# A change to a kernel

A Trainium2 kernel in Tile. Each change is traced through the code before it is run; then its result is given, and at the end why.

## The inputs

The reference program's inputs, by name, type and shape:

~~~text
x: float32 [32, 512, 64]
adj: float32 [512, 512]
L0_gnn_weight_self: float32 [64, 64]
L0_gnn_weight_neighbor: float32 [64, 64]
L0_gnn_bias: float32 [64]
L1_gnn_net_params: float32 [8192]
L2_gnn_W: float32 [64, 64]
L2_gnn_a: float32 [128]
L3_gnn_Wh: float32 [8, 64, 128]
L3_gnn_bh: float32 [8, 128]
L3_gnn_W_out: float32 [1024, 64]
L3_gnn_b_out: float32 [64]
~~~

## The kernel

This version passes the check below. Parts that the changes do not touch are left out, as marked.

~~~python
from contextlib import ExitStack
import concourse.bass as bass
import concourse.tile as tile
from concourse import mybir
from concourse.masks import make_identity
from concourse._compat import with_exitstack
F32 = mybir.dt.float32
AF = mybir.ActivationFunctionType
OP = mybir.AluOpType
AX = mybir.AxisListType
PSUM = bass.MemoryType.PSUM
P = 128
LN_EPS = 1e-5
GAT_NEG = -9000000000000000.0
FLOW_NEG = -1e16
BIG = 3.0e38
@with_exitstack
def fast_form(
    ctx: ExitStack,
    tc: tile.TileContext,
    x: bass.AP,
    adj: bass.AP,
# ... lines 23 to 34 left out
):
    nc = tc.nc
    B, N, F = x.shape
    C = N // P
    H, _, D = w_heads.shape
    G = min(8, B)
    NG = B // G
    F2 = 2 * F
    Q = P // 32
    const = ctx.enter_context(tc.tile_pool(name="const", bufs=1))
    xpool = ctx.enter_context(tc.tile_pool(name="xpool", bufs=1))
    tiny = ctx.enter_context(tc.tile_pool(name="tiny", bufs=4))
    ident = const.tile([P, P], F32, name="ident")
    make_identity(nc, ident)
    eps = const.tile([P, 1], F32, name="eps")
    nc.vector.memset(eps, LN_EPS)
    warm = tiny.tile([P, 1], F32, name="warm")
    nc.scalar.activation(warm, eps, AF.Sqrt)
    early = ctx.enter_context(tc.tile_pool(name="early", bufs=1))
    setup_ctx = ExitStack()
    setup = setup_ctx.enter_context(tc.tile_pool(name="setup", bufs=1))
    adj_p = setup.tile([P, C, C, P], F32, name="adj_p")
    adj_raw = setup.tile([P, C, N], F32, name="adj_raw", tag="raw")
    xs = [xpool.tile([P, G, C, F], F32, name=f"x{g}") for g in range(NG)]
    def load_x(g, k, step):
        nc.sync.dma_start(
            xs[g][:, k : k + step],
            x[g * G + k : g * G + k + step].rearrange("b (p c) f -> p b c f", c=C),
        )
# ... lines 64 to 66 left out
    def load_blockdiag(src, name):
        t = setup.tile([P, F2], F32, name=name)
        nc.vector.memset(t, 0.0)
        for k in range(2):
            nc.gpsimd.dma_start(t[k * F : (k + 1) * F, k * F : (k + 1) * F], src)
        return t
    ws2 = load_blockdiag(w_self, "ws2")
# ... lines 74 to 77 left out
    def load_row(src, name):
        t = setup.tile([P, F], F32, name=name)
        nc.gpsimd.dma_start(
            t, bass.AP(tensor=src.tensor, offset=src.offset, ap=[[0, P], [1, F]])
        )
        return t
    bias0_b = load_row(bias0, "bias0_b")
    a12 = const.tile([P, 2], F32, name="a12")
    b_out2 = const.tile([P, 1], F32, name="b_out2")
    wh_sb = const.tile([P, H, D], F32, name="wh_sb")
    for k in range(2):
        rows = slice(k * F, (k + 1) * F)
        nc.gpsimd.dma_start(a12[rows, :], a_gat.rearrange("(o f) -> f o", f=F))
        nc.gpsimd.dma_start(b_out2[rows, :], b_out.rearrange("(f o) -> f o", o=1))
        nc.sync.dma_start(wh_sb[rows], w_heads.rearrange("h f d -> f h d"))
    for k in range(4, G, 2):
# ... lines 94 to 96 left out
    wo_sb = const.tile([P, H, F], F32, name="wo_sb")
    nc.sync.dma_start(wo_sb, w_out.rearrange("(h d) f -> d h f", d=D))
    bh_raw = setup.tile([H, D], F32, name="bh_raw")
    nc.gpsimd.dma_start(bh_raw, b_heads)
    wgv = setup.tile([P, F + 1], F32, name="wgv")
    bh = const.tile([P, H], F32, name="bh")
    m2 = const.tile([P, H, F], F32, name="m2")
    bh01 = const.tile([P, H], F32, name="bh01")
    wa1 = setup.tile([P, P], F32, name="wa1")
    adj_t_ctx = ExitStack()
    adj_t_pool = adj_t_ctx.enter_context(tc.tile_pool(name="adjt", bufs=1))
    adj_t = adj_t_pool.tile([P, C, N], F32, name="adj_t")
    adj_f = adj_p.rearrange("p c k q -> p c (k q)")
    flow_neg = const.tile([P, C, N], F32, name="flow_neg")
    BC = B * C
    least = const.tile([P, BC + 1], F32, name="least")
    sound = const.tile([P, 2 + 2 * C], F32, name="sound")
    unsound = const.tile([1, 1], F32, name="unsound")
    least_out = const.tile([P, B // 2], F32, name="least_out")
    E_MAX = 5.0
    def masks():
        nc.vector.tensor_scalar(flow_neg, adj_f, 0.0, FLOW_NEG, op0=OP.is_equal, op1=OP.mult)
    root_d = const.tile([P, C], F32, name="root_d")
    urow = const.tile([P, N], F32, name="urow")
    def scales():
        own = tiny.tile([P, C], F32, name="own_edge")
# ... lines 123 to 130 left out
        root = tiny.tile([P, C], F32, name="root")
# ... lines 132 to 146 left out
    def judge_rows(c):
# ... lines 148 to 152 left out
        )
        nc.vector.tensor_tensor(t, t, adj_f[:, c], OP.subtract)
        nc.vector.scalar_tensor_tensor(t, t, -1.0, t, op0=OP.mult, op1=OP.max)
        nc.vector.scalar_tensor_tensor(
# ... lines 157 to 164 left out
    def halves(k):
        return slice(k * F, (k + 1) * F)
    def row_pair(name):
        return pairs_of[0].tile([P, 2, N], F32, name=name, tag="row")
    acc_of, pairs_of = [], []
    def acc(name, shape):
        return acc_of[0].tile(shape, F32, name=name, tag=acc_of[1])
    def judge():
        own = tiny.tile([P, 1], F32, name="own")
        nc.vector.tensor_reduce(own, sound, AX.X, OP.min)
        ps = acc("own_ps", [1, P])
        nc.tensor.transpose(ps, own, ident)
        nc.vector.tensor_reduce(unsound, ps, AX.X, OP.min)
        nc.vector.tensor_scalar(unsound, unsound, 0.0, None, op0=OP.is_equal)
    def order_adj():
        for c in range(C):
            (nc.vector.tensor_copy if c % 2 == 0 else nc.scalar.copy)(
                adj_p[:, c], adj_raw[:, c].rearrange("p (q k) -> p k q", k=C)
            )
    def transpose_adj(ps):
        for k in range(C):
            pt = ps.tile([P, N], F32, name="pt", tag="ps")
            for c in range(C):
                nc.tensor.transpose(pt[:, c * P : (c + 1) * P], adj_p[:, c, k, :], ident)
            nc.scalar.copy(adj_t[:, k, :], pt)
    def gat_weights():
# ... lines 191 to 196 left out
        wa = setup.tile([P, 2], F32, name="wa")
# ... lines 198 to 200 left out
        size = tiny.tile([P, 2], F32, name="size")
# ... lines 202 to 208 left out
    def flow_weights():
        whT = pairs_of[0].tile([P, H, 2, F], F32, name="whT", tag="row")
# ... lines 211 to 233 left out
    def pair_transpose(ps_pool, sb_tile, h, tag, evac, ps_tag="ps"):
        pt = ps_pool.tile([P, N], F32, name=f"{tag}_ps", tag=ps_tag)
        for c in range(C):
            nc.tensor.transpose(pt[:, c * P : (c + 1) * P], h[:, c], ident)
        t = sb_tile(tag)
        evac(t, pt)
        return t
    LATE = 7
    ROOM = 6
    tops = [const.tile([P, 32], F32, name=f"top{i}") for i in range(2)]
    for t in tops:
        nc.gpsimd.memset(t, 0.0)
    ones = const.tile([P, 32], F32, name="ones32")
    nc.gpsimd.memset(ones, 1.0)
    class Pair:
        def begin(self):
            self.p = {}
            self.top = tops[0]
            tops.append(tops.pop(0))
        def features(self, step):
            pass
        def make_hx(self):
            pass
        def make_g(self):
            pass
        def make_gs(self):
            pass
        def judge_product(self):
            pass
        def make_v(self):
            pass
        def y_pe(self):
            pass
        def y_act(self):
            pass
        def y_dve(self):
            pass
        def back(self):
            pass
        def back_dve(self):
            pass
        def back_pool(self):
            pass
        def store(self):
            pass
        def scores(self, r):
            g, x = self.terms()
            ps = ps_s.tile([P, 2, N], F32, name="s_ps", tag="s")
            self.s_ps[r] = ps
            for k in range(2):
                nc.tensor.matmul(
                    ps[:, k], lhsT=g[halves(k), r * P : (r + 1) * P], rhs=x[halves(k), :],
                    start=True, stop=True,
                )
        def maxima(self, r):
            if r == 0:
                self.begin()
            ps = self.s_ps.pop(r)
            self.p[r] = pbuf.tile([P, 2, N], F32, name="p_att")
            for k in range(2):
                at = k * C + r
                nc.vector.tensor_tensor_reduce(
                    out=self.p[r][:, k], in0=ps[:, k], in1=flow_neg[:, r], scale=-1.0,
                    scalar=BIG, op0=OP.add, op1=OP.min, accum_out=self.top[:, at : at + 1],
                )
        def spread_out(self):
            t = tiny.tile([P, 32], F32, name="top_t")
            nc.vector.transpose(t, self.top)
            self.top_row = dram.tile([2 * C, P], F32, name="top_row")
            for q in range(Q):
                nc.sync.dma_start(
                    self.top_row[:, q * 32 : (q + 1) * 32], t[q * 32 : q * 32 + 2 * C, :]
                )
        def spread_in(self):
            self.topb = wk.tile([P, 2, N], F32, name="topb")
            nc.sync.dma_start(
                self.topb.rearrange("p k n -> p (k n)"),
                self.top_row.rearrange("(o r) p -> o (r p)", o=1).to_broadcast([P, 2 * N]),
            )
        def shift(self, r):
            nc.gpsimd.tensor_tensor(self.p[r], self.p[r], self.topb, OP.subtract)
        def exps(self, r):
            to = self.p[r]
            if r % 2:
                to = self.joined = ps_s.tile([P, 2, N], F32, name="e_ps", tag="s")
            nc.scalar.activation(to, self.p[r], AF.Exp, scale=-1.0)
        def join(self, r):
            nc.vector.tensor_tensor(self.p[r], self.joined, self.p[r - 1], OP.add)
        def values(self, j):
            if j == 0:
                self.av = ps_v.tile([P, N], F32, name="av")
            for k in range(2):
                nc.tensor.matmul(
                    self.av[halves(k), :],
                    lhsT=self.v(k, j) if j % 2 else self.less_next(k, j),
                    rhs=self.p[j][:, k],
                    start=(j == 0), stop=(j == C - 1),
                )
        def totals(self):
            ps = ps_m.tile([P, N], F32, name="tot_ps", tag="m")
            for e in range(2):
                for k in range(2):
                    q = (2 * k + e) * 32
                    nc.tensor.matmul(
                        ps[q : q + 32, :], lhsT=ones, rhs=self.p[2 * e + 1][:, k],
                        start=True, stop=True,
                    )
            self.tot = wk.tile([P, N], F32, name="tot", bufs=1)
            self.parts = tiny.tile([P, 2, 8], F32, name="parts")
            nc.scalar.copy(self.tot, ps)
        def totals_out(self, e, queue):
            rows = self.tot.rearrange("(k e r) n -> k e r n", k=2, e=2)
            queue.dma_start(
                self.parts[:, e], rows[:, e, 0].rearrange("k (g i) -> k g i", i=8)
            )
        def recips(self):
            self.rec = tiny.tile([P, 8], F32, name="rec_flow")
            nc.vector.tensor_reduce(
                self.rec, self.parts.rearrange("p e i -> p i e"), AX.X, OP.add
            )
            nc.vector.reciprocal(self.rec, self.rec)
        def recips_out(self):
            self.rec_row = dram.tile([2, N], F32, name="rec_row")
            nc.sync.dma_start(
                self.rec_row.rearrange("k (g i) -> (k g) i", i=8), self.rec
            )
        def recips_in(self):
            self.recb = wk.tile([P, N], F32, name="recb")
            for k in range(2):
                nc.sync.dma_start(
                    self.recb[halves(k), :], self.rec_row[k : k + 1, :].to_broadcast([F, N])
                )
        def normalize(self):
            self.o = wk.tile([P, N], F32, name="o_att")
            nc.vector.tensor_tensor(self.o, self.av, self.recb, OP.mult)
    class Heads(Pair):
# ... lines 370 to 374 left out
        def __init__(self, b, i):
            self.b, self.i = b, i
            self.s_ps = {}
        def features(self, step):
            b = self.b
            if self.i:
                return
            mean, rstd = (t[:, b % 2] for t in flow_stats[b // 2])
            if step == 0:
                less = tiny.tile([P, C], F32, name="less")
                nc.scalar.mul(less, mean, -1.0)
                h = Heads.hn[b] = early.tile([P, C, F], F32, name="hn3", bufs=5)
                for c in range(C):
                    nc.scalar.activation(
                        h[:, c], xs[b // G][:, b % G, c], AF.Relu, bias=less[:, c : c + 1],
                        scale=1.0,
                    )
            elif step == 1:
                h = Heads.hn[b]
                for c in range(C):
                    nc.scalar.mul(h[:, c], h[:, c], rstd[:, c : c + 1])
            elif step == 2:
                h = Heads.hn[b]
                hs = Heads.hs[b] = early.tile([P, C, 2, F], F32, name="hs3", bufs=2)
                for c in range(C):
                    nc.scalar.mul(
                        hs[:, c], h[:, c, None].to_broadcast([P, 2, F]), root_d[:, c : c + 1]
                    )
                d = Heads.hd[b] = early.tile([P, C // 2, F], F32, name="hd3", bufs=5)
                nc.gpsimd.tensor_tensor(d, h[:, 0::2], h[:, 1::2], OP.subtract)
            else:
                nc.vector.tensor_reduce(
                    least[:, b * C : (b + 1) * C], Heads.hn[b], AX.X, OP.max
                )
        def make_hx(self):
            if self.i == 0:
                Heads.hx[self.b] = pair_transpose(
                    acc_of[0], lambda n: early.tile([P, N], F32, name=n, bufs=4),
                    Heads.hs.pop(self.b), "hx", nc.scalar.copy, acc_of[1],
                )
        def make_g(self):
# ... lines 416 to 432 left out
            for k in range(2):
                u = self.pair[k]
                u.g = early.tile([P, N], F32, name="g", bufs=3)
                nc.scalar.copy(u.g, pss[k])
        def y_pe(self):
            self.y = []
            for k in range(2):
                ps = ps_m.tile([P, N], F32, name="y_ps", tag="m")
                nc.tensor.matmul(
                    ps, lhsT=wh_sb[halves(k), 2 * self.i + k, :], rhs=self.o[halves(k), :],
                    start=True, stop=True,
                )
                self.y.append(ps)
        def y_act(self):
            self.cat = row_pair("cat")
            for k in range(2):
                h = 2 * self.i + k
                nc.scalar.activation(
                    self.cat[:, k], self.y[k], AF.Identity, bias=bh01[:, h : h + 1], scale=0.01
                )
                Heads.cat[self.b, h] = self.cat[:, k]
        def y_dve(self):
            for k in range(2):
                h = 2 * self.i + k
                nc.vector.scalar_tensor_tensor(
                    self.cat[:, k], self.y[k], bh[:, h : h + 1], self.cat[:, k],
                    op0=OP.add, op1=OP.max,
                )
        def terms(self):
            return self.g, self.x
        def v(self, k, j):
            return self.hnv[:, j, :]
        def less_next(self, k, j):
            return self.hdv[:, j // 2]
    class Out(Pair):
        def __init__(self, b):
            self.b = b
            self.s_ps = {}
        def product(self, h):
            if h == 0:
                self.gps = ps_g.tile([P, N], F32, name="gT_ps")
            for k in range(2):
                nc.tensor.matmul(
                    self.gps[halves(k), :], lhsT=wo_sb[:, h, :],
                    rhs=Heads.cat.pop((self.b + k, h)),
                    start=(h == 0), stop=(h == H - 1),
                )
        def keep_product(self):
            self.gT = wk.tile([P, N], F32, name="gT", bufs=LATE + 1)
            nc.scalar.copy(self.gT, self.gps)
        def make_v(self):
            ps = ps_m.tile([P, C, P], F32, name="gV_ps", tag="m")
            for c in range(C):
                nc.tensor.transpose(ps[:, c], self.gT[:, c * P : (c + 1) * P], ident)
            self.gV = wk.tile([P, C, P], F32, name="gV", bufs=1)
            nc.scalar.copy(self.gV, ps)
            self.gD = wk.tile([P, C // 2, P], F32, name="gD", bufs=1)
            nc.vector.tensor_tensor(
                self.gD, ps[:, 0::2], self.gV[:, 1::2], OP.subtract
            )
        def make_gs(self):
            self.gs = wk.tile([P, N], F32, name="gs")
            nc.gpsimd.tensor_tensor(self.gs, self.gT, urow, OP.mult)
        def judge_product(self):
            nc.vector.tensor_reduce(
                least_out[:, self.b // 2 : self.b // 2 + 1], self.gT, AX.X, OP.min,
                apply_absolute_value=True,
            )
        def terms(self):
            return self.gs, self.gs
        def v(self, k, j):
            return self.gV[:, j, halves(k)]
        def less_next(self, k, j):
            return self.gD[:, j // 2, halves(k)]
        def y_act(self):
            nc.scalar.activation(self.o, self.o, AF.Identity, bias=b_out2, scale=1.0)
        def back(self):
            self.ps = ps_m.tile([P, C, 2, F], F32, name="back_ps", tag="m")
            for c in range(C):
                nc.tensor.transpose(self.ps[:, c], self.o[:, c * P : (c + 1) * P], ident)
            y = row_pair("y")
            self.y, self.w = (
                y[:, k].rearrange("p (c k f) -> p c k f", k=2, c=C) for k in range(2)
            )
            nc.scalar.activation(self.w, self.ps, AF.Copy, bias=-1.0, scale=0.01)
        def back_dve(self):
            nc.vector.scalar_tensor_tensor(
                self.y, self.ps, -1.0, self.w, op0=OP.add, op1=OP.max
            )
        def back_pool(self):
            for k in range(2):
                nc.gpsimd.tensor_tensor(
                    self.y[:, :, k], self.y[:, :, k],
                    xs[self.b // G][:, self.b % G + k], OP.add,
                )
        def store(self):
            for k in range(2):
                nc.sync.dma_start(
                    out[self.b + k].rearrange("(p c) f -> p c f", c=C), self.y[:, :, k]
                )
    def any_zero():
        def across(src, rows, name):
            ps = ps_m.tile([P, P], F32, name=name, tag="m")
            n = src.shape[0]
            nc.tensor.transpose(ps[:rows, :n], src, ident[:n, :n])
            return ps[:rows, :n]
        own = tiny.tile([P, 1], F32, name="own")
        nc.vector.tensor_reduce(own, least, AX.X, OP.min)
        two = tiny.tile([1, 2], F32, name="two")
        nc.vector.tensor_reduce(two[:, 0:1], across(own, 1, "own_ps"), AX.X, OP.min)
        best = tiny.tile([B // 2, 2], F32, name="best")
        nc.vector.tensor_reduce(
            best,
            across(least_out, B // 2, "out_ps").rearrange("b (k f) -> b k f", k=2),
            AX.X, OP.max,
        )
        worst = tiny.tile([B // 2, 1], F32, name="worst")
        nc.vector.tensor_reduce(worst, best, AX.X, OP.min)
        nc.vector.tensor_reduce(
            two[:, 1:2], across(worst, 1, "worst_ps"), AX.X, OP.min
        )
        flag = tiny.tile([1, 1], F32, name="flag")
        nc.vector.tensor_reduce(flag, two, AX.X, OP.min)
        nc.vector.scalar_tensor_tensor(
            again, flag, 0.0, unsound, op0=OP.is_equal, op1=OP.max
        )
    def planned(units, products):
        class Nothing:
            def __getattr__(self, name):
                return lambda *args: None
        nothing = Nothing()
        def period(t):
            def unit(lag):
                return units[t - lag] if 0 <= t - lag < len(units) else nothing
            now, ahead = unit(0), unit(-1)
            for r in range(2, C):
                now.scores(r)
            unit(3).recips_in()
            unit(1).shift(0)
            unit(1).exps(0)
            unit(2).totals()
            unit(2).totals_out(1, nc.scalar)
            u, h = products.get(t - 1, (None, 0))
            if u and h == H - 1:
                u.keep_product()
            unit(1).shift(2)
            unit(1).exps(2)
            for r in range(2, C):
                now.maxima(r)
            now.spread_out()
            unit(2).totals_out(0, nc.sync)
            now.spread_in()
            for r in range(2):
                ahead.scores(r)
            unit(4).y_pe()
            unit(4).y_act()
            unit(3).normalize()
            for r in range(2):
                ahead.maxima(r)
            unit(4).back()
            unit(4).y_dve()
            unit(4).back_dve()
            unit(1).shift(1)
            unit(1).exps(1)
            for j in range(C):
                unit(2).values(j)
            u, h = products.get(t, (None, 0))
            if u:
                u.product(h)
            unit(2).recips()
            unit(2).recips_out()
            unit(1).join(1)
            unit(1).shift(3)
            unit(1).exps(3)
            unit(5).back_pool()
            unit(-2).make_gs()
            unit(5).store()
            unit(1).join(3)
            unit(-3).features(3)
            unit(-2).judge_product()
            unit(1).make_v()
            unit(-4).make_hx()
            unit(-2).make_g()
            for step in range(3):
                for lag, odd in ((step - 7, 0), (step - 11, 1)):
                    u = unit(lag)
                    if getattr(u, "i", None) == 0 and u.b % 2 == odd:
                        u.features(step)
            if t == len(units):
                any_zero()
        return period
    flow = []
    due = []
    products = {}
    late = []
    for b in range(0, B, 2):
        out_unit = Out(b)
        for i in range(H // 2):
            pair = [Heads(b + k, i) for k in range(2)]
            for k in range(2):
# ... lines 633 to 635 left out
                if k:
                    for e in range(2):
                        products[len(flow) + 3 + e] = out_unit, 2 * i + e
                if due and len(flow) >= due[0][0]:
                    v = due.pop(0)[1]
                    (flow if v.b < B - 2 - 2 * LATE else late).append(v)
        due.append((len(flow) + LATE, out_unit))
    flow += late + [due.pop()[1]]
    assert not due and len(late) == LATE
    flow_period = planned(flow, products)
    flow_stats = [None] * (B // 2)
    with (
        tc.tile_pool(name="pairs_a", bufs=H + 3) as pairs,
        tc.tile_pool(name="ln_a", bufs=3) as lnp,
        tc.tile_pool(name="h_a", bufs=6) as hap,
        tc.tile_pool(name="work_a", bufs=2) as work,
        tc.tile_pool(name="ps_a", bufs=4, space=PSUM) as ps_t,
        tc.tile_pool(name="ps_o", bufs=2, space=PSUM) as ps_o,
        tc.tile_pool(name="ps_g", bufs=2, space=PSUM) as ps_g,
    ):
        M = B // 2
        def pair_of(i):
            b = 2 * i
            return xs[b // G][:, b % G : b % G + 2]
        def centre(to, i):
            x4 = pair_of(i)
            mean = tiny.tile([P, 2, C], F32, name="mean", bufs=B // 2 + 12)
            nc.vector.tensor_reduce(mean, x4, AX.X, OP.add)
            nc.vector.tensor_scalar(mean, mean, 1.0 / F, None, op0=OP.mult)
            nc.vector.tensor_tensor(
                to, x4, mean[:, :, :, None].to_broadcast([P, 2, C, F]), OP.subtract
            )
            return mean
        class Norm:
            def __init__(self, i):
                self.i = i
            def a(self):
                self.h = hap.tile([P, C, 2, F], F32, name="hn")
                self.hv = self.h.rearrange("p c k f -> p k c f")
                centre(self.hv, self.i)
            def square(self):
                self.sq = lnp.tile([P, 2, C, F], F32, name="sq")
                nc.scalar.activation(self.sq, self.hv, AF.Square)
            def relu(self):
                for k in range(2):
                    nc.vector.scalar_tensor_tensor(
                        self.hv[:, k], self.hv[:, k], 0.0,
                        self.rstd[:, k, :, None].to_broadcast([P, C, F]),
                        op0=OP.max, op1=OP.mult,
                    )
        class Spread:
            def __init__(self):
                self.var = tiny.tile([P, 4, 2, C], F32, name="var")
                self.norms = []
            def add(self, n):
                nc.vector.tensor_reduce(self.var[:, len(self.norms)], n.sq, AX.X, OP.add)
                self.norms.append(n)
            def root(self):
                self.m = len(self.norms)
                if self.m:
                    self.std = tiny.tile([P, 4, 2, C], F32, name="std")
                    nc.scalar.activation(
                        self.std[:, : self.m], self.var[:, : self.m], AF.Sqrt,
                        bias=eps, scale=1.0 / F,
                    )
            def turn(self):
                if self.m:
                    rstd = tiny.tile([P, 4, 2, C], F32, name="rstd", bufs=B // 2 + 9)
                    nc.vector.reciprocal(rstd[:, : self.m], self.std[:, : self.m])
                    for j, n in enumerate(self.norms):
                        n.rstd = rstd[:, j]
        def neighbours(lhs):
            p = ps_t.tile([P, N], F32, name="nt_ps", tag="ps")
            for k in range(C):
                nc.tensor.matmul(
                    p, lhsT=lhs(k), rhs=adj_t[:, k, :], start=(k == 0), stop=(k == C - 1)
                )
            return p
        def copied(p, tag):
            t = work.tile([P, N], F32, name=tag, bufs=1 + (tag == "nt1b"))
            nc.scalar.copy(t, p)
            return t
        def flipped(h, tag):
            return pair_transpose(
                ps_t, lambda n: work.tile([P, N], F32, name=n, bufs=1), h, tag,
                nc.scalar.copy,
            )
        def project(terms, tag):
            p = ps_o.tile([P, C, 2, F], F32, name=tag, tag="po")
            for c in range(C):
                for i, (t, w) in enumerate(terms):
                    nc.tensor.matmul(
                        p[:, c],
                        lhsT=t[:, c * P : (c + 1) * P],
                        rhs=w,
                        start=(i == 0),
                        stop=(i == len(terms) - 1),
                    )
            return p
        class Gat:
            def __init__(self, i, h):
                self.i, self.h = i, h
            def flip(self):
                self.ht = flipped(self.h, "ht2")
            def prepare(self):
                self.wh_ps = [
                    ps_t.tile([P, C, F + 1], F32, name="wh_ps", tag="ps") for b in range(2)
# ... lines 743 to 750 left out
                e1 = ps_t.tile([P, N], F32, name="e1_ps", tag="ps")
# ... lines 752 to 756 left out
                self.v = work.tile([P, 2 * C, F + 1], F32, name="v")
                self.q = tiny.tile([P, 2 * C], F32, name="q")
# ... lines 759 to 765 left out
            def weigh(self):
                for b in range(2):
                    v = self.v[:, b * C : (b + 1) * C]
                    nc.vector.tensor_tensor(
                        v[:, :, :F], self.wh_ps[b][:, :, :F],
                        v[:, :, F:].to_broadcast([P, C, F]), OP.mult,
                    )
            def scores(self, part):
                self.s = getattr(self, "s", []) + [row_pair("s") for b in range(C // 2)]
                for b in range(part * C, (part + 1) * C):
                    nc.vector.scalar_tensor_tensor(
                        self.s[b // 2][:, b % 2], self.c, self.q[:, b : b + 1],
                        mask_t[b // C][:, b % C], op0=OP.max, op1=OP.mult,
                    )
            def values(self, rows=range(C)):
                if 0 in rows:
                    self.acc = [
                        ps_g.tile([P, C, F + 1], F32, name="acc") for k in range(2)
                    ]
                for r in rows:
                    for b in range(2 * C):
                        for k in range(2):
                            nc.tensor.matmul(
                                self.acc[k][:, r],
                                lhsT=self.s[b // 2][halves(k), b % 2, r * P : (r + 1) * P],
                                rhs=self.v[halves(k), b],
                                start=(b == 0), stop=(b == 2 * C - 1),
                            )
            def end(self):
                self.read()
                self.rest()
            def read(self):
                rec = tiny.tile([P, 2, C], F32, name="rec")
                self.sq = o = work.tile([P, 2, C, F], F32, name="o")
                for k in range(2):
                    nc.vector.reciprocal(rec[:, k], self.acc[k][:, :, F])
                    nc.vector.tensor_tensor(
                        o[:, k], self.acc[k][:, :, :F],
                        rec[:, k, :, None].to_broadcast([P, C, F]), OP.mult,
                    )
            def rest(self):
                o = self.sq
                e = row_pair("e")[:, 0].rearrange("p (k c f) -> p k c f", k=2, c=C)
                nc.scalar.activation(e, o, AF.Exp)
                x4 = pair_of(self.i)
                nc.vector.scalar_tensor_tensor(x4, o, 0.0, x4, op0=OP.max, op1=OP.add)
                nc.vector.scalar_tensor_tensor(x4, e, 1.0, x4, op0=OP.min, op1=OP.add)
                self.mean = centre(o, self.i)
                nc.scalar.activation(o, o, AF.Square)
                ended.append(self)
        n0, n1, n2, gat = {}, {}, {}, {}
        ended = []
        nt1b, z, po0 = {}, {}, {}
        def make(store, i):
            if 0 <= i < M:
                store[i] = Norm(i)
                return store[i]
        acc_of[:] = ps_t, "ps"
        pairs_of[:] = [pairs]
        def start():
            n = make(n0, 0)
            n.a()
            n.square()
            s = Spread()
            s.add(n)
            s.root()
            s.turn()
            n.relu()
            order_adj()
            transpose_adj(ps_t)
        def ends(i):
            po = project([(nt1b.pop(i), wl2[1])], "po1b")
            x4 = pair_of(i)
            for k in range(2):
                nc.vector.scalar_tensor_tensor(
                    x4[:, k], po[:, :, k, :], 0.0, x4[:, k], op0=OP.max, op1=OP.add
                )
        def middle(nt1):
            po = project([(nt1, wl2[0])], "po1a")
            z = work.tile([P, C, F2], F32, name="z", bufs=1)
            nc.scalar.activation(z, po.rearrange("p c b f -> p c (b f)"), AF.Relu)
            return z
        def slot(k, more):
            l0, l1 = 0 <= k < M, 0 <= k - 2 < M
            if l0:
                x2 = pair_of(k).rearrange("p k c f -> p (k c) f")
                nc.gpsimd.tensor_tensor(
                    x2, x2, bias0_b[:, None, :].to_broadcast([P, 2 * C, F]), OP.add
                )
# ... lines 855 to 923 left out
        def fill(n):
            p = ps_t.tile([P, N], F32, name="fill_ps", tag="ps")
            for i in range(n):
                nc.tensor.matmul(p, lhsT=ident, rhs=adj_t[:, 0, :], start=True, stop=True)
# ... lines 928 to 1003 left out
        mask_t = [
            setup.tile([P, C, N], F32, name=f"mask{b}", tag=("raw", "mask")[b])
            for b in range(2)
        ]
        def edges():
            for b in range(2):
                for k in range(2):
                    blocks = mask_t[b][:, k::2]
                    nc.vector.tensor_scalar(
                        blocks[halves(k)], adj_t[halves(k), b * C // 2 : (b + 1) * C // 2],
                        0.0, None, op0=OP.is_gt,
                    )
                    nc.sync.dma_start(blocks[halves(1 - k)], blocks[halves(k)])
# ... lines 1017 to 1039 left out
    pairs_of[:] = [ctx.enter_context(tc.tile_pool(name="pairs_b", bufs=H - 2))]
    pbuf = ctx.enter_context(tc.tile_pool(name="pbuf", bufs=4 * C - 2))
    wk = ctx.enter_context(tc.tile_pool(name="work_b", bufs=2))
    dram = ctx.enter_context(
        tc.tile_pool(name="dram", bufs=4, space=bass.MemoryType.DRAM)
    )
    ps_s = ctx.enter_context(tc.tile_pool(name="ps_s", bufs=2, space=PSUM))
    ps_m = ctx.enter_context(tc.tile_pool(name="ps_m", bufs=2, space=PSUM))
    ps_g = ctx.enter_context(tc.tile_pool(name="ps_g", bufs=1, space=PSUM))
    ps_v = ctx.enter_context(tc.tile_pool(name="ps_v", bufs=1, space=PSUM))
# ... lines 1050 to 1058 left out
    ):
        for k in range(-1, len(flow) + ROOM):
            flow_period(k)
@with_exitstack
# ... lines 1063 to 1078 left out
):
    nc = tc.nc
    B, N, F = x.shape
    C = N // P
    H, _, D = w_heads.shape
    G = min(8, B)
    NG = B // G
    F2 = 2 * F
    const = ctx.enter_context(tc.tile_pool(name="const", bufs=1))
    xpool = ctx.enter_context(tc.tile_pool(name="xpool", bufs=1))
    tiny = ctx.enter_context(tc.tile_pool(name="tiny", bufs=4))
    adj_p = const.tile([P, C, C, P], F32, name="adj_p")
    setup_ctx = ExitStack()
    setup = setup_ctx.enter_context(tc.tile_pool(name="setup", bufs=1))
    adj_raw = setup.tile([P, C, N], F32, name="adj_raw")
    nc.sync.dma_start(adj_raw, adj.rearrange("(p c) m -> p c m", c=C))
    xs = []
    for g in range(NG):
        xg = xpool.tile([P, G, C, F], F32, name=f"x{g}")
# ... lines 1098 to 1100 left out
    def load_blockdiag(src, name):
        t = const.tile([P, F2], F32, name=name)
        nc.vector.memset(t, 0.0)
        for k in range(2):
            nc.gpsimd.dma_start(t[k * F : (k + 1) * F, k * F : (k + 1) * F], src)
        return t
    ws2 = load_blockdiag(w_self, "ws2")
# ... lines 1108 to 1111 left out
    def load_row(src, name):
        t = const.tile([P, F], F32, name=name)
        nc.gpsimd.dma_start(
            t, bass.AP(tensor=src.tensor, offset=src.offset, ap=[[0, P], [1, F]])
        )
        return t
    bias0_b = load_row(bias0, "bias0_b")
    b_out_b = load_row(b_out, "b_out_b")
    a1 = const.tile([P, 2], F32, name="a1")
    nc.vector.memset(a1, 0.0)
    a2 = const.tile([P, 1], F32, name="a2")
    wh_sb = const.tile([P, H, D], F32, name="wh_sb")
    for k in range(2):
        rows = slice(k * F, (k + 1) * F)
        nc.gpsimd.dma_start(a1[rows, k : k + 1], a_gat[0:F].rearrange("(f o) -> f o", o=1))
        nc.gpsimd.dma_start(a2[rows, :], a_gat[F : 2 * F].rearrange("(f o) -> f o", o=1))
        nc.gpsimd.dma_start(wh_sb[rows], w_heads.rearrange("h f d -> f h d"))
    wo_sb = const.tile([P, H, F], F32, name="wo_sb")
    nc.gpsimd.dma_start(wo_sb, w_out.rearrange("(h d) f -> d h f", d=D))
    bh_raw = setup.tile([H, D], F32, name="bh_raw")
    nc.gpsimd.dma_start(bh_raw, b_heads)
    ident = const.tile([P, P], F32, name="ident")
    make_identity(nc, ident)
    eps = const.tile([P, 1], F32, name="eps")
    nc.vector.memset(eps, LN_EPS)
    a2b = const.tile([P, P], F32, name="a2b")
# ... lines 1138 to 1141 left out
    wgT2 = const.tile([P, F2], F32, name="wgT2")
    bh = const.tile([P, H], F32, name="bh")
    adj_t_ctx = ExitStack()
    adj_t_pool = adj_t_ctx.enter_context(tc.tile_pool(name="adjt", bufs=1))
    adj_t = adj_t_pool.tile([P, C, N], F32, name="adj_t")
    with tc.tile_pool(name="ps_setup", bufs=2, space=PSUM) as ps:
        for k in range(C):
            pt = ps.tile([P, N], F32, name="pt")
# ... lines 1150 to 1152 left out
        pw = ps.tile([P, N], F32, name="pt")
        nc.tensor.transpose(pw[:, :P], wg2, ident)
        nc.vector.tensor_copy(wgT2, pw[:, :P])
        pb = ps.tile([P, N], F32, name="pt")
        nc.tensor.transpose(pb[:, :H], bh_raw, ident[:H, :H])
        nc.vector.tensor_copy(bh, pb[:, :H])
    def stats(pool, g):
# ... lines 1160 to 1162 left out
        mean = tiny.tile([P, nb], F32, name="mean", bufs=NG + 1)
        nc.vector.tensor_reduce(mean, x3, AX.X, OP.add)
        nc.vector.tensor_scalar(mean, mean, 1.0 / F, None, op0=OP.mult)
        sq = pool.tile([P, nb, F], F32, name="sq")
        nc.vector.tensor_tensor(
            sq, x3, mean[:, :, None].to_broadcast([P, nb, F]), OP.subtract
        )
        nc.gpsimd.tensor_tensor(sq, sq, sq, OP.mult)
        var = tiny.tile([P, nb], F32, name="var")
        nc.vector.tensor_reduce(var, sq, AX.X, OP.add)
        std = tiny.tile([P, nb], F32, name="std")
        nc.scalar.activation(std, var, AF.Sqrt, bias=eps, scale=1.0 / F)
        rstd = tiny.tile([P, nb], F32, name="rstd", bufs=NG + 1)
        nc.vector.reciprocal(rstd, std)
        return mean, rstd
    def norm(pool, g, j, st):
        mean, rstd = st
        h = pool.tile([P, C, 2, F], F32, name="hn")
        for k in range(2):
            b = 2 * j + k
            cols = slice(b * C, (b + 1) * C)
            nc.vector.tensor_tensor(
                h[:, :, k, :], xs[g][:, b],
                mean[:, cols, None].to_broadcast([P, C, F]), OP.subtract,
            )
            nc.vector.scalar_tensor_tensor(
# ... lines 1189 to 1192 left out
    def pair_transpose(ps_pool, sb_pool, h, tag, evac):
        pt = ps_pool.tile([P, N], F32, name=f"{tag}_ps", tag="ps")
        for c in range(C):
            nc.tensor.transpose(pt[:, c * P : (c + 1) * P], h[:, c], ident)
        t = sb_pool.tile([P, N], F32, name=tag)
        evac(t, pt)
        return t
    gat_stats = []
    with (
        tc.tile_pool(name="ln_a", bufs=2) as lnp,
        tc.tile_pool(name="h_a", bufs=G // 2 + 2) as hap,
        tc.tile_pool(name="work_a", bufs=3) as wk,
        tc.tile_pool(name="ps_a", bufs=4, space=PSUM) as ps_t,
        tc.tile_pool(name="ps_o", bufs=4, space=PSUM) as ps_o,
    ):
        def neighbours(lhs, tag):
            p = ps_t.tile([P, N], F32, name=f"{tag}_ps", tag="ps")
            for k in range(C):
                nc.tensor.matmul(
                    p, lhsT=lhs(k), rhs=adj_t[:, k, :], start=(k == 0), stop=(k == C - 1)
                )
            t = wk.tile([P, N], F32, name=tag)
            nc.scalar.copy(t, p)
            return t
        def project(terms, tag):
            p = ps_o.tile([P, C, 2, F], F32, name=tag, tag="po")
            for c in range(C):
                for i, (t, w) in enumerate(terms):
                    nc.tensor.matmul(
                        p[:, c],
                        lhsT=t[:, c * P : (c + 1) * P],
                        rhs=w,
                        start=(i == 0),
                        stop=(i == len(terms) - 1),
                    )
            return p
        for g in range(NG):
            xg = xs[g]
            st = stats(lnp, g)
            hs = [norm(hap, g, j, st) for j in range(G // 2)]
            nc.gpsimd.tensor_tensor(
                xg.rearrange("p b c f -> p (b c) f"),
                xg.rearrange("p b c f -> p (b c) f"),
# ... lines 1236 to 1247 left out
            for j in range(G // 2):
                h = norm(hap, g, j, st)
                nt = neighbours(lambda k: h[:, k], "nt1")
                for i, w in enumerate(wl2):
                    po = project([(nt, w)], f"po1_{i}")
                    if i < len(wl2) - 1:
                        z = wk.tile([P, C, F2], F32, name="z")
# ... lines 1255 to 1264 left out
    soft = ctx.enter_context(tc.tile_pool(name="soft", bufs=2))
    wk = ctx.enter_context(tc.tile_pool(name="work_b", bufs=2))
    ps_s = ctx.enter_context(tc.tile_pool(name="ps_s", bufs=2, space=PSUM))
    ps_t = ctx.enter_context(tc.tile_pool(name="ps_t", bufs=2, space=PSUM))
    ps_v = ctx.enter_context(tc.tile_pool(name="ps_v", bufs=2, space=PSUM))
    ps_p = ctx.enter_context(tc.tile_pool(name="ps_p", bufs=2, space=PSUM))
    cap_ctx = ExitStack()
    cap_pool = cap_ctx.enter_context(tc.tile_pool(name="cap", bufs=1))
    cap = cap_pool.tile([P, C, N], F32, name="cap")
    adj_f = adj_p.rearrange("p c k q -> p c (k q)")
    nc.vector.tensor_scalar(cap, adj_f, 0.0, GAT_NEG, op0=OP.is_le, op1=OP.mult)
    for r in range(C):
        capb = soft.tile([P, N], F32, name="t_att")
        nc.vector.tensor_scalar(capb, adj_f[:, r], 0.0, BIG, op0=OP.is_gt, op1=OP.mult)
        nc.vector.tensor_tensor(cap[:, r], cap[:, r], capb, OP.add)
    class Unit:
        wide = False
        def begin(self):
            self.p = soft.tile([P, C, N], F32, name="p_att", bufs=3)
            self.sum = tiny.tile([P, C], F32, name="sum_att")
            self.negmax = tiny.tile([P, C], F32, name="negmax")
        def exp(self, r, logits, sign):
            nc.scalar.activation(
                self.p[:, r, :],
                logits,
                AF.Exp,
                bias=self.negmax[:, r : r + 1],
                scale=sign,
                accum_out=self.sum[:, r : r + 1],
            )
        def normalize(self):
            rec = tiny.tile([P, C], F32, name="rec")
            nc.vector.reciprocal(rec, self.sum)
            for r in range(C):
                nc.gpsimd.tensor_scalar(
                    self.p[:, r, :], self.p[:, r, :], rec[:, r : r + 1], 1.0,
                    op0=OP.mult, op1=OP.mult,
                )
        def transpose(self, j):
            if j == 0:
                self.pt = soft.tile([P, C, N], F32, name="pt_att")
            ps = ps_t.tile([P, N], F32, name="pt_ps")
            for r in range(C):
                nc.tensor.transpose(
                    ps[:, r * P : (r + 1) * P], self.p[:, r, j * P : (j + 1) * P], ident
                )
            nc.scalar.copy(self.pt[:, j, :], ps)
        def values(self, j):
            if self.wide:
                if j == 0:
                    self.av = ps_v.tile([P, N], F32, name="av", tag="av")
                nc.tensor.matmul(
                    self.av, lhsT=self.v(j), rhs=self.pt[:, j, :],
                    start=(j == 0), stop=(j == C - 1),
                )
            elif j == C - 1:
                self.av = ps_v.tile([P, C, F], F32, name="av_n", tag="av")
                for c in range(C):
                    for k in range(C):
                        nc.tensor.matmul(
                            self.av[:, c, :],
                            lhsT=self.pt[:, k, c * P : (c + 1) * P],
                            rhs=self.v(k),
                            start=(k == 0),
                            stop=(k == C - 1),
                        )
            if j == C - 1:
                self.end()
    def flow_rows(u, r, lhsT, rhs):
        ps = ps_s.tile([P, N], F32, name="s_ps")
        nc.tensor.matmul(ps, lhsT=lhsT, rhs=rhs, start=True, stop=True)
        s = soft.tile([P, N], F32, name="s_att")
        nc.vector.tensor_tensor(s, ps, adj_f[:, r, :], OP.mult)
        t = soft.tile([P, N], F32, name="t_att")
        nc.vector.tensor_scalar(t, s, 0.0, FLOW_NEG, op0=OP.is_equal, op1=OP.mult)
        ns = soft.tile([P, N], F32, name="ns_att")
# ... lines 1341 to 1345 left out
    class Gat(Unit):
        pair = {}
        def __init__(self, b):
            self.b = b
        def prep(self):
            b = self.b
            k = b % 2
            if k == 0:
                h = norm(wk, b // G, (b % G) // 2, gat_stats[b // G])
                ht = pair_transpose(ps_p, wk, h, "ht2", nc.vector.tensor_copy)
                pw = ps_p.tile([P, N], F32, name="wht_ps", tag="ps")
                nc.tensor.matmul(pw, lhsT=wgT2, rhs=ht, start=True, stop=True)
                wht = wk.tile([P, N], F32, name="wht")
                nc.vector.tensor_copy(wht, pw)
                pv = ps_p.tile([P, C, F2], F32, name="wh_ps", tag="ps")
# ... lines 1361 to 1365 left out
                wh = wk.tile([P, C, F2], F32, name="wh2")
                nc.scalar.copy(wh, pv)
                pe = ps_p.tile([P, C, 2], F32, name="e1_ps", tag="ps")
# ... lines 1369 to 1373 left out
                e1 = tiny.tile([P, C, 2], F32, name="e1")
# ... lines 1375 to 1379 left out
            pe2 = ps_p.tile([P, N], F32, name="e2_ps", tag="ps")
            nc.tensor.matmul(pe2, lhsT=a2b[rows, :], rhs=q["wht"][rows, :], start=True, stop=True)
            self.e2 = wk.tile([P, N], F32, name="e2")
            nc.scalar.copy(self.e2, pe2)
        def front(self, r):
            if r == 0:
                self.begin()
            e = soft.tile([P, N], F32, name="s_att")
            nc.vector.tensor_scalar(e, self.e2, self.e1[:, r, self.k : self.k + 1], None, op0=OP.add)
            l = soft.tile([P, N], F32, name="t_att")
            nc.vector.scalar_tensor_tensor(l, e, 0.2, e, op0=OP.mult, op1=OP.max)
            m = soft.tile([P, N], F32, name="ns_att")
            nc.vector.tensor_tensor(m, l, cap[:, r, :], OP.min)
            nc.vector.tensor_reduce(self.negmax[:, r : r + 1], m, AX.X, OP.max, negate=True)
            self.exp(r, m, 1.0)
        def v(self, j):
            return self.wh[:, j, self.k * F : (self.k + 1) * F]
        def end(self):
            av = self.av
            lo = wk.tile([P, C, F], F32, name="lo")
            nc.vector.tensor_scalar(lo, av, 0.0, None, op0=OP.min)
            nc.scalar.activation(lo, lo, AF.Exp)
            nc.vector.scalar_tensor_tensor(lo, lo, -1.0, av, op0=OP.add, op1=OP.max)
            xb = xs[self.b // G][:, self.b % G]
            nc.vector.tensor_tensor(xb, xb, lo, OP.add)
    class Head(Unit):
# ... lines 1406 to 1408 left out
        def __init__(self, b, h):
            self.b, self.h = b, h
        def prep(self):
# ... lines 1412 to 1423 left out
            pt = ps_p.tile([P, N], F32, name="hT_ps", tag="ps")
            nc.tensor.matmul(pt, lhsT=w, rhs=hx, start=True, stop=True)
            self.hT = wk.tile([P, N], F32, name="hT", bufs=3)
            nc.vector.tensor_copy(self.hT, pt)
            pv = ps_p.tile([P, C, D], F32, name="hV_ps", tag="ps")
# ... lines 1429 to 1432 left out
            self.hV = wk.tile([P, C, D], F32, name="hV", bufs=4)
            nc.scalar.copy(self.hV, pv)
        def front(self, r):
            if r == 0:
                self.begin()
            flow_rows(self, r, self.hT[:, r * P : (r + 1) * P], self.hT)
        def v(self, j):
            return self.hV[:, j, :]
        def end(self):
            o = wk.tile([P, N], F32, name="o_att")
            nc.scalar.activation(o, self.av, AF.Identity, bias=bh[:, self.h : self.h + 1])
            cat = wk.tile([P, N], F32, name="cat", bufs=H + 5)
            nc.vector.scalar_tensor_tensor(cat, o, 0.01, o, op0=OP.mult, op1=OP.max)
            Head.cat[self.b].append(cat)
    class Out(Unit):
        def __init__(self, b):
            self.b = b
        def prep(self):
            cat = Head.cat[self.b]
            pt = ps_p.tile([F, N], F32, name="g_ps", tag="ps")
# ... lines 1453 to 1456 left out
            self.gT = wk.tile([F, N], F32, name="gT")
            nc.vector.tensor_copy(self.gT, pt)
            pv = ps_p.tile([P, C, F], F32, name="gV_ps", tag="ps")
            for c in range(C):
                nc.tensor.transpose(pv[:, c], self.gT[:, c * P : (c + 1) * P], ident[:F, :F])
            self.gV = wk.tile([P, C, F], F32, name="gV")
            nc.scalar.copy(self.gV, pv)
        def front(self, r):
            if r == 0:
                self.begin()
            flow_rows(self, r, self.gT[:, r * P : (r + 1) * P], self.gT)
        def v(self, j):
            return self.gV[:, j, :]
        def end(self):
            o = wk.tile([P, C, F], F32, name="o_out")
            nc.vector.tensor_tensor(
                o, self.av, b_out_b[:, None, :].to_broadcast([P, C, F]), OP.add
            )
            nc.vector.scalar_tensor_tensor(o, o, 0.01, o, op0=OP.mult, op1=OP.max)
            xb = xs[self.b // G][:, self.b % G]
            nc.vector.tensor_tensor(xb, xb, o, OP.add)
            nc.sync.dma_start(out[self.b].rearrange("(p c) f -> p c f", c=C), xb)
    LAG = 3
    def run(units):
        units = units + [None] * 3
        units[0].prep()
        for k in range(len(units) * C):
            i, r = divmod(k, C)
            if units[i]:
                units[i].front(r)
                if r == C - 1:
                    units[i].normalize()
            for back, step in ((C + LAG, "transpose"), (C + LAG + 1, "values")):
                if k >= back:
                    u, j = divmod(k - back, C)
                    if units[u]:
                        getattr(units[u], step)(j)
            if r == 1 and i + 1 < len(units) and units[i + 1]:
                units[i + 1].prep()
    run([Gat(b) for b in range(B)])
    cap_ctx.close()
    with tc.tile_pool(name="ln_c", bufs=1) as lnp:
# ... lines 1499 to 1507 left out
def gnn_stack_kernel(tc: tile.TileContext, *args: bass.AP):
    nc = tc.nc
    with tc.tile_pool(name="flag", bufs=1) as pool:
        again = pool.tile([1, 1], mybir.dt.int32, name="again")
        fast_form(tc, *args, again)
        with tc.If(nc.values_load(again[0:1, 0:1])):
            general_form(tc, *args)
_INS = [
# ... lines 1516 to 1521 left out
def kernel(**inputs):
# ... lines 1523 to 1529 left out
    for name in _INS:
        a = _np.ascontiguousarray(inputs[name])
        arrays[f"in_{name}_dram"] = a
        args.append(
            nc.dram_tensor(
# ... lines 1535 to 1538 left out
    args.append(nc.dram_tensor("out_0_dram", shape, _mybir.dt.float32, kind="ExternalOutput").ap())
# ... lines 1540 to 1544 left out
~~~

## The check

Each version is built for the chip and then run in the instruction-level simulator with its race detector on. The run must end, and the outputs must be finite and agree with the reference within bounds. A version can fail by a data race, a semaphore race, a deadlock, NaN or inf, wrong values, a read of memory that it has not written, or a refusal by the build. The simulator fills memory that was never written with NaN and refuses most reads of bytes that still belong to an earlier tile. Tile gives a tile its slot at its first write; tiles of one tag take their slots in the order in which the code first writes them, while other ready work may be reordered; a deadlock over slots is found when the kernel is built.

## Change 1, to the kernel above

~~~diff
--- before.py
+++ after.py
@@ -264,6 +264,8 @@
             pass
         def y_pe(self):
             pass
+        def bias(self):
+            pass
         def y_act(self):
             pass
         def y_dve(self):
@@ -310,8 +312,8 @@
                 self.topb.rearrange("p k n -> p (k n)"),
                 self.top_row.rearrange("(o r) p -> o (r p)", o=1).to_broadcast([P, 2 * N]),
             )
-        def shift(self, r):
-            nc.gpsimd.tensor_tensor(self.p[r], self.p[r], self.topb, OP.subtract)
+        def shift(self, r, engine):
+            engine.tensor_tensor(self.p[r], self.p[r], self.topb, OP.subtract)
         def exps(self, r):
             to = self.p[r]
             if r % 2:
@@ -504,7 +506,7 @@
             return self.gV[:, j, halves(k)]
         def less_next(self, k, j):
             return self.gD[:, j // 2, halves(k)]
-        def y_act(self):
+        def bias(self):
             nc.scalar.activation(self.o, self.o, AF.Identity, bias=b_out2, scale=1.0)
         def back(self):
             self.ps = ps_m.tile([P, C, 2, F], F32, name="back_ps", tag="m")
@@ -568,14 +570,18 @@
             for r in range(2, C):
                 now.scores(r)
             unit(3).recips_in()
-            unit(1).shift(0)
+            unit(6).store()
+            unit(4).bias()
+            if t != 1:
+                unit(1).shift(0, nc.gpsimd)
             unit(1).exps(0)
             unit(2).totals()
             unit(2).totals_out(1, nc.scalar)
             u, h = products.get(t - 1, (None, 0))
             if u and h == H - 1:
                 u.keep_product()
-            unit(1).shift(2)
+            if t != 1:
+                unit(1).shift(2, nc.gpsimd)
             unit(1).exps(2)
             for r in range(2, C):
                 now.maxima(r)
@@ -589,10 +595,14 @@
             unit(3).normalize()
             for r in range(2):
                 ahead.maxima(r)
+            if t == 1:
+                for r in (0, 2, 1, 3):
+                    unit(1).shift(r, nc.vector)
             unit(4).back()
             unit(4).y_dve()
             unit(4).back_dve()
-            unit(1).shift(1)
+            if t != 1:
+                unit(1).shift(1, nc.gpsimd)
             unit(1).exps(1)
             for j in range(C):
                 unit(2).values(j)
@@ -602,11 +612,11 @@
             unit(2).recips()
             unit(2).recips_out()
             unit(1).join(1)
-            unit(1).shift(3)
+            if t != 1:
+                unit(1).shift(3, nc.gpsimd)
             unit(1).exps(3)
             unit(5).back_pool()
             unit(-2).make_gs()
-            unit(5).store()
             unit(1).join(3)
             unit(-3).features(3)
             unit(-2).judge_product()
@@ -618,7 +628,7 @@
                     u = unit(lag)
                     if getattr(u, "i", None) == 0 and u.b % 2 == odd:
                         u.features(step)
-            if t == len(units):
+            if t == len(units) + 1:
                 any_zero()
         return period
     flow = []
~~~

### Trace

1. The diff in order, without judgement.
   - `Pair` gains an empty `bias`.
   - `shift(self, r, engine)` now takes its engine. It touches `p_att` and `topb` in SBUF.
   - `Out.y_act` becomes `Out.bias`, an in-place ScalarE pass over `o_att`.
   - At the head of `period`, `unit(6).store()` and `unit(4).bias()` are added. `shift(0)` is guarded by `t != 1`.
   - `shift(2)` gets the same guard.
   - After `ahead.maxima`, for `t == 1`, four VectorE shifts run in the order 0, 2, 1, 3.
   - `shift(1)` and `shift(3)` get the guard.
   - `unit(5).store()` is removed.
   - `any_zero()` moves from `t == len(units)` to `len(units) + 1`.

2. Names and signatures. `Out` no longer defines `y_act`, so `unit(4).y_act()` on an Out falls to the `pass` in `Pair`. `Heads` has no `bias` and inherits the new `pass`. `nothing` answers any name with any arguments, so `shift(0, nc.gpsimd)` on an absent unit is harmless. Every printed call of `shift` passes two arguments. This closes.

3. Move of the bias. For Out unit u, `unit(3).normalize()` at t = u+3 writes `self.o`. At t = u+4 `unit(4).bias()` rewrites it, and later in that period `unit(4).back()` transposes it. The order normalize, bias, back holds in the code, and Tile orders the three through the tile's accesses. `o_att` has 2 slots. Unit u+1 allocates its own in period u+4, after the bias, and unit u+2 needs u's slot only in period u+5, after `back` in u+4. This closes.

4. Move of the store. For Out unit u, `row_pair("y")` is first written in `back` at t = u+4, `back_pool` adds at t = u+5, and the store now runs at the head of t = u+6. Is a `row` slot held too long? The old store stood at the end of period u+5, and no `row_pair` call lies between that place and the head of u+6. The same tile order on tag `row` therefore sees the store before the next first write. The last unit L-1, with L = `len(flow)`, stores at t = L+5. The loop `range(-1, len(flow) + ROOM)` with `ROOM = 6` ends at L+5, so the store is reached. This closes.

5. `any_zero` at L+1. It allocates three tiles of tag `m` and reads `least`, `least_out` and `unsound`, all written earlier. L+1 lies within the loop. `again` is written before the `tc.If` after `fast_form`. This closes.

6. First trips of the units. At t = -1, `ahead` is `units[0]`: `scores(0)`, `scores(1)` and `maxima(0)`, `maxima(1)` write `p[0]` and `p[1]`. At t = 0, `now` is `units[0]`: `scores(2)`, `scores(3)`, `maxima(2)`, `maxima(3)`, then `spread_out` and `spread_in` fill `topb`. At t = 1, `unit(1)` is `units[0]`.

7. Are the shifts of `units[0]` still before their exponentials? The calls on it at t = 1, in trace order, are:
   - `shift(0, nc.gpsimd)` is skipped.
   - `exps(0)` runs with no guard.
   - `shift(2, nc.gpsimd)` is skipped.
   - `exps(2)` runs with no guard.
   - The loop `for r in (0, 2, 1, 3): unit(1).shift(r, nc.vector)` runs.
   - `exps(1)`, `join(1)`, `exps(3)` and `join(3)` follow.

   For r = 1 and 3 the shift precedes the exponential. For r = 0 and 2 it follows it. Tile takes dependencies from the order in which the code traces accesses: `exps(0)` reads and writes `self.p[0]`, and the later shift reads and writes the same tile. The shift is ordered after the exponential, so there is no race, but the arithmetic is swapped.

8. The numbers. `maxima` stores -(s + flow_neg) with its row minimum -m. The right value is exp(-(p - topb)) = exp(s - m) where the edge exists and 0 elsewhere. At t = 1, `exps(0)` gives exp(s), or 0 when masked, since exp(-1e16) is 0. The shift then subtracts topb = -m, giving exp(s) + m, or m at masked entries. `p[2]` is treated the same way.

9. Where it goes. `join(1)` adds `p[0]` into `p[1]`, and `join(3)` adds `p[2]` into `p[3]`. At t = 2 `totals` sums `p[1]` and `p[3]`, and `values` multiplies `p[0]` to `p[3]`. Numerator and denominator both hold the bad weights. For one column, blocks 0 and 2 weigh exp(s) + m while blocks 1 and 3 weigh exp(s - m), and masked neighbours in blocks 0 and 2 receive weight m. The common factor does not cancel. `units[0]` is a Heads unit, since `flow` starts with the pair loops (three lines there are left out), so it feeds `cat`, `product` and the output of its batch.

10. Is it finite? exp(s) overflows only for s above about 88, and m is a row maximum of s. Nothing printed gives scores that large, and `E_MAX = 5.0` belongs to another part. A zero total is not indicated. Finite values are the likely form.

11. Could the error vanish? Only where m is near zero. Scores carry the edge scales `root_d` and `urow` (`scales` is partly left out), so m may be modest and the damage limited to one unit. `general_form` would recompute the output if `again` were set, and its trigger is partly left out. Both leave some room.

12. The VectorE shift itself. Both SBUF inputs and the output are full 128-partition tiles starting at partition 0, so the quadrant hang described by the Trainium skill's VectorE page does not arise. Slots: `pbuf` holds 14. At t = 1 `units[0]` has 4 live, `units[1]` 4 and `units[2]` 2, ten in all. `topb` has 2 slots, and at t = 1 the tiles of units 0 and 1 are live; the third is written at t = 2, after the shifts. The `s` tiles in PSUM keep their order: the two of `ahead` are read by `maxima` before the shifts, and `exps(1)` takes a slot afterwards. No cycle appears.

13. Later periods. For t = 2 and on, each `shift(r, nc.gpsimd)` stands directly before its `exps(r)`, as before. The fault is confined to the first unit.

14. Weighing. Steps 2 to 5 and 12 close for build, slots and ordering. Step 7 is certain on every schedule: the exponentials of blocks 0 and 2 of `units[0]` are taken before the shift, and the shift then spoils their result. The forecast is finite but wrong values, with a small chance that small maxima or the fallback hide them.

Verdict before the run: it gives wrong values (chance of passing: 6 in 100).

### Result

The version produced NaN or inf.

~~~text
NonfiniteError: dt.float32@p_att_4009_set:[[1024, 128], [1, 1024]]_acted has 2222 nonfinite elements, 1.69525146484375%
~~~

## Why change 1 failed

Another version passed the same check. Against the failing version:

~~~diff
--- before.py
+++ after.py
@@ -574,7 +574,7 @@
             unit(4).bias()
             if t != 1:
                 unit(1).shift(0, nc.gpsimd)
-            unit(1).exps(0)
+                unit(1).exps(0)
             unit(2).totals()
             unit(2).totals_out(1, nc.scalar)
             u, h = products.get(t - 1, (None, 0))
@@ -582,7 +582,7 @@
                 u.keep_product()
             if t != 1:
                 unit(1).shift(2, nc.gpsimd)
-            unit(1).exps(2)
+                unit(1).exps(2)
             for r in range(2, C):
                 now.maxima(r)
             now.spread_out()
@@ -598,12 +598,14 @@
             if t == 1:
                 for r in (0, 2, 1, 3):
                     unit(1).shift(r, nc.vector)
+                    if r < 3:
+                        unit(1).exps(r)
             unit(4).back()
             unit(4).y_dve()
             unit(4).back_dve()
             if t != 1:
                 unit(1).shift(1, nc.gpsimd)
-            unit(1).exps(1)
+                unit(1).exps(1)
             for j in range(C):
                 unit(2).values(j)
             u, h = products.get(t, (None, 0))
~~~

At `t == 1` the diff guards `shift(0, nc.gpsimd)` and `shift(2, nc.gpsimd)` but leaves `unit(1).exps(0)` and `unit(1).exps(2)` unguarded. The VectorE shifts come only after `ahead.maxima`. Tile keeps the traced order on each tile, so the exponential of blocks 0 and 2 of `units[0]` reads unshifted values. `maxima` leaves the negated masked score, and `exps` uses `scale=-1.0`, so the result is exp(s) instead of exp(s - m). In fp32 exp passes the largest finite number near s = 88.7. The message reports 2222 of 128 × 1024 = 131072 elements, 1.695%, in a `p_att` tile.

The name fits: even blocks write `self.p[r]`, while odd blocks write `e_ps`. That the elements are inf from overflow is likely; the message says only nonfinite.

The rule comes from the code: `topb` must be subtracted before `AF.Exp`. Hunks 1 and 2 put `exps(0)` and `exps(2)` under the guard, and hunk 3 runs them after their shifts. Hunk 3 also keeps `exps(1)` from running twice. This cures the order. In the first kernel each shift stood directly before its exponential.

A chip would be harmed too, since the program order is wrong and even finite results would be exp(s) + m; not run there.

The trace in hindsight. Steps 7 to 9 found the real fault. Step 10 chose the wrong form: "Nothing printed gives scores that large". Nothing printed bounds them either. The unshifted scores are plain products from `scores`, and the kernel spends `spread_out`, `spread_in` and `shift` on subtracting a maximum. With that subtraction bypassed, the exponential has no upper bound, so overflow should have ranked first, before any comparison with the reference. The step treated a missing bound as a small value. It also set `E_MAX = 5.0` aside as belonging "to another part" without a printed use to show it.

Step 11 adds that m "may be modest" because of `root_d` and `urow`; that was a guess about magnitudes and gives no limit. Step 14 carried both into "finite but wrong values". The slot counts in step 12 recount correctly: 4 + 4 + 2 = 10 of 14 `p_att` slots. No second fault was named.

To carry over. When a change moves or guards the max subtraction of a softmax, check that every exponential of that block moves with it. If one runs unshifted and the code does not bound the scores, expect overflow in the exponential before wrong final values.
